# A change to a kernel

A Trainium2 kernel in raw Bass. Each change is traced through the code before it is run; then its result is given, and at the end why.

## The inputs

From the reference program:

~~~python
kernel_name = 'mk_audio_tower_d2_tok_audfeat768_r4_44afe1'
~~~

The reference program's inputs, by name, type and shape:

~~~text
x: float32 [64, 64, 192]
L0_tok_Wq: float32 [8, 16]
L0_tok_bq: float32 [8]
L0_tok_Wkv: float32 [16, 16]
L0_tok_bkv: float32 [8]
L0_attn_ln_w: float32 [192]
L0_attn_ln_b: float32 [192]
L0_attn_W_in: float32 [192, 1030]
L0_attn_conv_w: float32 [640, 1, 4]
L0_attn_conv_b: float32 [640]
L0_attn_A_log: float32 [6]
L0_attn_D: float32 [6]
L0_attn_dt_bias: float32 [6]
L0_attn_norm_w: float32 [384]
L0_attn_W_out: float32 [384, 192]
L0_ffn_w_fc: float32 [192, 6144]
L0_ffn_w_proj: float32 [6144, 192]
L0_ffn_w_gate: float32 [192, 8]
L1_attn_W_qkv: float32 [192, 576]
L1_attn_b_qkv: float32 [576]
L1_ffn_Wg: float32 [3, 192]
L1_ffn_W1: float32 [3, 192, 768]
L1_ffn_b1: float32 [3, 768]
L1_ffn_W2: float32 [3, 768, 192]
L1_ffn_b2: float32 [3, 192]
~~~

## The kernel

This version passes the check below. Parts that the changes do not touch are left out, as marked.

~~~python
from contextlib import ExitStack
import concourse.bass as bass
import numpy as np
from concourse import mybir
F32 = mybir.dt.float32
BF16 = mybir.dt.bfloat16
F32R = mybir.dt.float32r
I32 = mybir.dt.int32
U32 = mybir.dt.uint32
ALU = mybir.AluOpType
ACT = mybir.ActivationFunctionType
AX_X = mybir.AxisListType.X
P = 128
BLK = 32
D = 192
HD = 96
N_TOK = 2048
TILES = N_TOK // P
FR, FR2 = 16, 8
NH, HP = 6, 64
DI = NH * HP
DS = 128
CONV = DI + 2 * DS
KC = 4
NIN = 2 * DI + 2 * DS + NH
SB = 512
# ... lines 27 to 33 left out
def constant_table():
# ... lines 35 to 54 left out
    at, n = {}, 0
    for name, a in parts.items():
        at[name] = (n, a.shape[1])
        n += a.shape[1]
    return np.concatenate([a.astype(np.float32) for a in parts.values()], axis=1), at
PARAMS = [("bq", 1), ("bkv", 1), ("ln_w", 2), ("ln_b", 2), ("conv_w", 20), ("conv_b", 5), ("skip", 3), ("norm_w", 3),
          ("b_qk", 4), ("A_log", NH), ("dt_bias", NH), ("bq_row", P), ("b_v", D), ("wq", 64), ("wk", 64), ("wv", 64)]
def param_places():
    at, n = {}, 0
    for name, w in PARAMS:
        at[name] = (n, w)
        n += w
    return at, n
class Tile:
    def __init__(self, k, odd):
        self.k, self.odd, self.i = k, odd, k * 2 + odd
def pipelined(eng, n, stages, depth, straight=False, steps=2):
    first = depth + 1
    first += (n - first) % steps
    def step(t, turn=0):
        for lag, stage in stages:
            i = t - lag
            if 0 <= i and (i < n or not isinstance(turn, int)):
                stage(Tile(turn * (steps // 2) + i // 2, i % 2))
    if straight or first >= n:
        for t in range(n + depth - 1):
            step(t)
        return
    for t in range(first):
        step(t)
    with eng.Fori(0, (n - first) // steps) as turn:
        for t in range(first, first + steps):
            step(t, turn)
    for t in range(n, n + depth - 1):
        step(t)
def need(eng, sem, value):
    if not (isinstance(value, int) and value <= 0):
        eng.wait_ge(sem, value)
def need_alone(eng, m, *counts):
    counts = [(sem, value if isinstance(value, int) else eng.snap(value)) for sem, value in counts]
    if not all(isinstance(value, int) for _, value in counts):
        eng.wait_ge(m.loaded, 16)
    for sem, value in counts:
        need(eng, sem, value)
def after_first(eng, sem, turn, value):
    if not (isinstance(turn, int) and turn == 0):
        eng.wait_ge(sem, value)
def build(nc, dram):
    with ExitStack() as ctx:
        def sb(name, shape, dt=F32):
            return ctx.enter_context(nc.sbuf_tensor(name, shape, dt))
        m = Memory(nc, ctx, sb)
        ps = ctx.enter_context(nc.psum_tensor("psum", [P, 8, 512], F32))
        banks = [ps[:, n, :] for n in range(8)]
        with ExitStack() as early:
            s = SsmMemory(nc, early)
            with ExitStack() as inputs:
                s.hold_inputs(inputs)
                merge_frames(nc, dram, m, s, banks)
                project_in(nc, dram, m, s, banks)
# ... lines 115 to 117 left out
        with ExitStack() as late:
            w = ExpertMemory(nc, late)
            w.load(nc, dram)
            with ExitStack() as first:
                w.hold_first(nc, first)
                dispatch(nc, m, banks, 1, E1, 2 * TILES, m.pick[:, :], m.slot1, m.expert1, m.token1, T1, w)
# ... lines 124 to 127 left out
            choose_one(nc, m, banks)
            dispatch(nc, m, banks, 2, E2, TILES, m.pick2[:, :], None, m.expert2, m.token2, T2, None, m.score2, m.score_slot, m.out_row)
            experts(nc, m, ps, 2, E2, T2, m.expert2, m.token2, dram["x2"], dram["out"], [w.w1_high, w.w1_low], w.w2, w.b2, ACT.Gelu,
                    (w.w2_loaded, 32), (dram["h4"], m.score_slot, m.out_row))
class Memory:
    def __init__(self, nc, ctx, sb):
        table, at = constant_table()
# ... lines 135 to 137 left out
        self.n_early = sum(at["after"][:1])
        self.c = {n: self.const[:, a:a + w] for n, (a, w) in at.items()}
        self.p = {n: self.param[:, a:a + w] for n, (a, w) in places.items()}
        self.h = sb("h", [P, TILES, D])
        self.dt = sb("dt", [P, TILES * NH])
        self.dt_a = sb("dt_a", [P, TILES * NH])
# ... lines 144 to 146 left out
        self.w_gate = sb("w_gate", [HD, 2, E1])
        self.w_fc_low = sb("w_fc_low", [HD, E1 * 2 * HID], F32R)
        self.w_fc = self.w_fc_low[:, :].bitcast(F32)
        self.w_qkv = sb("w_qkv", [HD, 2, 3 * D])
        self.wg = sb("wg", [HD, 2, E2])
# ... lines 152 to 163 left out
        self.w_in_loaded = ctx.enter_context(nc.semaphore("w_in_loaded"))
# ... lines 165 to 170 left out
class ExpertMemory:
    def __init__(self, nc, ctx):
        self.w_proj = ctx.enter_context(nc.sbuf_tensor("w_proj", [P, E1 * HC * D], F32))
        self.w1_low = ctx.enter_context(nc.sbuf_tensor("w1_low", [HD + 1, E2 * 2 * HID], F32R))
# ... lines 175 to 184 left out
    def hold_first(self, nc, ctx):
        self.w_fc_high = ctx.enter_context(nc.sbuf_tensor("w_fc_high", [HD, E1 * 2 * HID], F32R))
    def hold_second(self, nc, ctx):
        self.w1_high = ctx.enter_context(nc.sbuf_tensor("w1_high", [HD + 1, E2 * 2 * HID], F32R))
        self.w2 = ctx.enter_context(nc.sbuf_tensor("w2", [P, E2 * HC * D], F32))
        self.b2 = ctx.enter_context(nc.sbuf_tensor("b2", [1, E2 * D], F32))
class SsmMemory:
    def __init__(self, nc, ctx):
        def sb(name, shape):
            return ctx.enter_context(nc.sbuf_tensor(name, shape, F32))
        self.nc, self.semaphores = nc, []
        self.xbc = sb("xbc", [P, 5, N_TOK])
        self.sz = sb("sz", [P, 3, N_TOK])
# ... lines 198 to 205 stand in the diff
def merge_frames(nc, dram, m, s, banks):
    with ExitStack() as ctx:
        def sb(name, shape, dt=F32):
            return ctx.enter_context(nc.sbuf_tensor(name, shape, dt))
        def sem(name):
            return s.semaphore(name)
        c, p = m.c, m.p
        G = 64
        x = s.sz[:, :, :].rearrange("p c t -> p (c t)").rearrange("p (i h d) -> p i h d", i=TILES, h=2)
        w_qk = sb("w_qk", [P, 2, G])
        wq_sc = sb("wq_scaled", [P, G])
# ... lines 217 to 232 stand in the diff
        w_in = s.xbc[0:HD, :, :].rearrange("p c t -> p (c t)")[:, 0:2 * NIN].rearrange("p (c n) -> p c n", c=2)
        st = sb("bn_sums", [P, 2, 6])
# ... lines 235 to 258 stand in the diff
            @block.sync
            def _(sp):
                sp.dma_start(m.const[:, 0:m.n_early], dram["const"][:, 0:m.n_early]).then_inc(early, 16)
                for i in range(TILES):
                    sp.dma_start(x[:, i, :, :], x_rows[i:i + 1, :, :, :].rearrange("a p h d -> (a p) h d")).then_inc(x_in[i], 16)
                sp.dma_start(m.const[:, m.n_early:], dram["const"][:, m.n_early:]).then_inc(m.loaded, 16)
                sp.dma_start(m.w_fc, dram["w_fc"]).then_inc(m.w_fc_loaded, 16)
                sp.dma_start(m.w_qkv[:, :, :], dram["w_qkv"].rearrange("(c p) n -> p c n", p=HD)).then_inc(m.w_qkv_loaded, 16)
                sp.dma_start(m.wg[:, :, :], dram["wg"].rearrange("(c p) e -> p c e", p=HD)).then_inc(m.wg_loaded, 16)
            @block.tensor
# ... lines 269 to 277 stand in the diff
                    for ch in range(3):
                        for half in range(2):
                            last = nc.tensor.matmul(ps_qk[t.odd][half * G:half * G + G, ch, :], x[:, t.i, half, ch * G:(ch + 1) * G],
                                                    w_qk[:, :, :].rearrange("p w n -> p (w n)"), start=True, stop=True)
                    last.then_inc(qk_mm, 1)
                def score(t):
                    pe.wait_ge(qk_ev, t.i + 1)
                    need(pe, s_min, t.i)
                    for ch in range(3):
                        for half in range(2):
                            at = slice(half * G, half * G + G)
                            last = nc.tensor.matmul(ps_s[at, :], qk[at, t.odd, ch, 0:G], qk[at, t.odd, ch, G:2 * G], start=ch == 0, stop=ch == 2)
                    last.then_inc(s_mm, 1)
                def turn_probs(t):
                    if t.i == 0:
                        pe.wait_ge(wv_ev, 1)
                    pe.wait_ge(p_norm, t.i + 1)
# ... lines 295 to 305 stand in the diff
                    for half in range(2):
                        last = nc.tensor.matmul(ps_o[half * G:half * G + G, :], ct[:, t.odd, half * G:half * G + G], x[:, t.i, half, :], start=True, stop=True)
# ... lines 308 to 326 stand in the diff
                act.dma_start(w_in, dram["w_in"].rearrange("(c p) n -> p c n", p=HD)).then_inc(m.w_in_loaded, 16)
                act.dma_start(m.w_out[:, :, :], dram["w_out"].rearrange("(c p) n -> p c n", p=P)).then_inc(m.w_out_loaded, 16)
                act.dma_start(m.w_gate[:, :, :], dram["w_gate"].rearrange("(c p) e -> p c e", p=HD)).then_inc(m.w_gate_loaded, 16)
                act.wait_ge(early, 16)
                act.activation(hb[:, 0:1], c["ones"][:, 0:1], ACT.Exp)
                act.wait_ge(params, 16)
                act.wait_ge(wv_mm, 1)
                act.activation(wv_t[:, :], ps_wv, ACT.Identity).then_inc(wv_ev, 1)
                def exponent(t):
                    act.wait_ge(s_min, t.i + 1)
                    need(act, p_norm, t.i - 1)
                    act.activation(pr[:, t.odd, :], s_m[:, t.odd, :], ACT.Exp, bias=least[:, t.odd:t.odd + 1], scale=-1.0,
                                   accum_out=rs[:, t.odd, 0:1]).then_inc(p_exp, 1)
                def take_probs(t):
                    act.wait_ge(pt_mm, t.i + 1)
                    need(act, c_mm, t.i - 1)
                    act.activation(pt[:, t.odd, :], ps_pt, ACT.Identity).then_inc(pt_ev, 1)
                def take_h(t):
# ... lines 345 to 363 stand in the diff
                dve.wait_ge(params, 16)
                sel = c["frame_sel"]
# ... lines 366 to 380 stand in the diff
                    nc.vector.tensor_tensor(qk[:, t.odd, :, :], ps_qk[t.odd], b_qk[:, :, :].rearrange("p w n -> p (w n)").unsqueeze(1).to_broadcast([P, 3, 2 * G]),
                                            ALU.add).then_inc(qk_ev, 1)
                def bar_and_least(t):
                    dve.wait_ge(s_mm, t.i + 1)
                    need(dve, p_exp, t.i - 1)
                    nc.vector.tensor_tensor_reduce(s_m[:, t.odd, :], ps_s, c["group_bar"], 1.0, 3e38, ALU.add, ALU.min,
                                                   least[:, t.odd:t.odd + 1]).then_inc(s_min, 1)
                def invert(t):
                    dve.wait_ge(p_exp, t.i + 1)
                    nc.vector.reciprocal(rs[:, t.odd, 1:2], rs[:, t.odd, 0:1]).then_inc(r_inv, 1)
                def normalise(t):
                    dve.wait_ge(r_inv, t.i + 1)
# ... lines 393 to 402 stand in the diff
                    nc.vector.tensor_tensor(ct[:, t.odd, :].rearrange("p (h n) -> p h n", h=2), ps_c.rearrange("p (h n) -> p h n", h=2),
                                            wq_sc[:, :].unsqueeze(1).to_broadcast([P, 2, G]), ALU.add).then_inc(c_ev, 1)
                def sum_rows(t):
                    dve.wait_ge(h_out, t.i + 1)
# ... lines 407 to 452 stand in the diff
            return ctx.enter_context(nc.sbuf_tensor(name, shape, dt))
        def sem(name):
            return s.semaphore(name)
        p = m.p
        n_dt = TILES * NH
        mag, ex, one_ex, ln1, back = (sb(n, [P, n_dt]) for n in ("dt_mag", "dt_exp", "dt_one_exp", "dt_log", "dt_back"))
        e_a = sb("exp_A", [P, NH])
        pre = sb("conv_out", [P, 5, SB])
        mag_done, exp_done, one_done, log_done, back1, back2, back3, sp_done, ea_done, a_done = (sem(n) for n in (
            "dt_mag_ready", "dt_exp_ready", "dt_one_exp_ready", "dt_log_ready", "dt_rounded", "dt_lost_ready",
            "dt_log_mended", "dt_softplus_ready", "exp_A_ready", "dt_A_ready"))
        proj, gate_out, tap3, taps, conv_silu = (sem(n) for n in ("projected", "gate_ready", "last_tap_done", "taps_done", "conv_ready"))
        chunks = [("conv", 0, 3), ("conv", 1, 4), ("gate", 0, 0), ("conv", 2, 5), ("conv", 3, 6), ("gate", 1, 1), ("conv", 4, 7), ("gate", 2, 2)]
        at = {(kind, c): n for n, (kind, c, _) in enumerate(chunks)}
        bank_of = {"conv": banks[0:5], "gate": banks[5:8]}
        with nc.Block() as block:
            @block.tensor
            def _(pe):
                def superblock(j):
                    for kind, c, ch in chunks:
                        if kind == "conv":
                            after_first(pe, taps, j, 3 * (5 * (j - 1) + c + 1))
                        else:
# ... lines 476 to 482 stand in the diff
                with pe.Fori(1, N_TOK // SB) as j:
                    superblock(j)
            @block.scalar
            def _(act):
                act.activation(e_a[:, :], p["A_log"], ACT.Exp).then_inc(ea_done, 1)
                act.wait_ge(mag_done, 1)
                act.activation(ex[:, :], mag[:, :], ACT.Exp, scale=-1.0).then_inc(exp_done, 1)
                act.wait_ge(one_done, 1)
                act.activation(ln1[:, :], one_ex[:, :], ACT.Ln).then_inc(log_done, 1)
# ... lines 492 to 494 left out
                def first_tap(j, c):
                    act.wait_ge(proj, 8 * j + at["conv", c] + 1)
                    after_first(act, conv_silu, j, 5 * (j - 1) + c + 1)
                    act.activation(pre[:, c, :], banks[c][:, :], ACT.Identity, bias=p["conv_b"][:, c:c + 1],
                                   scale=p["conv_w"][:, 4 * c + 3:4 * c + 4]).then_inc(tap3, 1)
                def silu(j, c):
                    act.wait_ge(taps, 3 * (5 * j + c + 1))
                    act.activation(s.xbc[:, c, bass.ds(j * SB, SB)], pre[:, c, :], ACT.Silu).then_inc(conv_silu, 1)
                def gate(j, c):
                    act.wait_ge(proj, 8 * j + at["gate", c] + 1)
                    act.activation(s.sz[:, c, bass.ds(j * SB, SB)], banks[5 + c][:, :], ACT.Silu).then_inc(gate_out, 1)
# ... lines 506 to 520 left out
                with act.Fori(1, N_TOK // SB) as j:
                    superblock(j)
            @block.vector
            def _(dve):
                nc.vector.scalar_tensor_tensor(mag[:, :], m.dt[:, :], -1.0, m.dt[:, :], ALU.mult, ALU.max).then_inc(mag_done, 1)
                dve.wait_ge(exp_done, 1)
                nc.vector.tensor_scalar(one_ex[:, :], ex[:, :], 1.0, None, ALU.add).then_inc(one_done, 1)
                dve.wait_ge(one_done, 1)
                nc.vector.tensor_scalar(back[:, :], one_ex[:, :], -1.0, None, ALU.add).then_inc(back1, 1)
                dve.wait_ge(back1, 1)
                nc.vector.tensor_tensor(mag[:, :], ex[:, :], back[:, :], ALU.subtract).then_inc(back2, 1)
                dve.wait_ge(back2, 1)
                dve.wait_ge(log_done, 1)
                nc.vector.tensor_tensor(one_ex[:, :], ln1[:, :], mag[:, :], ALU.add).then_inc(back3, 1)
                dve.wait_ge(back3, 1)
                nc.vector.scalar_tensor_tensor(m.dt[:, :], m.dt[:, :], 0.0, one_ex[:, :], ALU.max, ALU.add).then_inc(sp_done, 1)
                dve.wait_ge(sp_done, 1)
                dve.wait_ge(ea_done, 1)
                nc.vector.scalar_tensor_tensor(m.dt_a[:, :].rearrange("p (i h) -> p i h", h=NH), m.dt[:, :].rearrange("p (i h) -> p i h", h=NH), -1.0,
                                               e_a[:, :].unsqueeze(1).to_broadcast([P, TILES, NH]), ALU.mult, ALU.mult).then_inc(a_done, 1)
                def superblock(j):
                    for c in range(5):
                        full = pre[:, c, :].rearrange("p (b t) -> p b t", t=BLK)
                        src = banks[c][:, :].rearrange("p (b t) -> p b t", t=BLK)
                        for back_by in range(1, KC):
# ... lines 546 to 549 left out
                            nc.vector.scalar_tensor_tensor(full[:, :, back_by:], src[:, :, :BLK - back_by], p["conv_w"][:, 4 * c + 3 - back_by:4 * c + 4 - back_by],
                                                           full[:, :, back_by:], ALU.mult, ALU.add).then_inc(taps, 1)
                superblock(0)
                with dve.Fori(1, N_TOK // SB) as j:
                    superblock(j)
def state_space(nc, dram, m, s, ps):
    with ExitStack() as ctx:
        def sb(name, shape, dt=F32):
            return ctx.enter_context(nc.sbuf_tensor(name, shape, dt))
        def sem(name):
            return s.semaphore(name)
        c, p = m.c, m.p
        xb = sb("xbc_tile", [P, 2, 5, P])
        a_upto = sb("dt_a_upto", [P, 2, NH, BLK])
        ex = sb("decays", [P, 2, NH, BLK])
        gm = sb("bc_masked", [P, 2, P])
        mix = sb("mix", [P, 2, NH, 4, BLK])
# ... lines 567 to 573 left out
        mv = sb("bn_mean_var2", [P, 2, 2])
        xf = sb("xf_tile", [P, 2, D])
        xft = sb("xf_turned", [HD, 2, 2, P])
# ... lines 577 to 579 left out
        ps_d = ps[:, 0, 0:NH * BLK]
# ... lines 581 to 585 left out
        ps_u = ps[0:HD, 6, 0:256].rearrange("p (c t) -> p c t", c=2)
        ps_l = ps[:, 7, 0:E1]
        xb_in = [sem("xbc_in_even"), sem("xbc_in_odd")]
        (wo_ready, upto_done, d_mm, gx_mm, exp_done, g_done, x_done, mix_done, y_mm, xd_done, skip_done, gate_done, sq_done, sum2, sum3, q_mm, ms_done, rms_done,
         o_mm, h_done, sums, mean_var, eps_done, rstd_done, xf_done, u_mm, u_out, l_mm, l_out, top_done, ix_done, kept, picked) = (sem(n) for n in (
# ... lines 591 to 594 left out
        row_sent = [sem("xf_sent_even"), sem("xf_sent_odd")]
        def row(t, i):
            return t[:, bass.ds(i, 1), :].rearrange("p a d -> p (a d)")
        with nc.Block() as block:
            @block.sync
            def _(sp):
                def copy_tile(t):
                    need(sp, gx_mm, t.i - 1)
                    sp.dma_start(xb[:, t.odd, :, :], s.xbc[:, :, bass.ds(t.i * P, P)]).then_inc(xb_in[t.odd], 16)
                def store(t):
                    sp.wait_ge(xf_done, t.i + 1)
                    sp.dma_start(dram["x1"][bass.ds(t.i * P, P), :], xf[:, t.odd, :]).then_inc(row_sent[t.odd], 16)
                pipelined(sp, TILES, [(8, store), (0, copy_tile)], 12)
# ... lines 608 to 610 left out
            def _(pe):
# ... lines 612 to 616 left out
                    nc.tensor.matmul(ps_d, c["after"], a_upto[:, t.odd, :, :].rearrange("p h t -> p (h t)"), start=True, stop=True).then_inc(d_mm, 1)
# ... lines 618 to 622 left out
                        last = nc.tensor.transpose(ps_x[:, ch * P:(ch + 1) * P], xb[:, t.odd, ch, :], c["ident"])
# ... lines 624 to 639 left out
                def add_squares(t):
                    pe.wait_ge(sum3, t.i + 1)
                    nc.tensor.matmul(ps_q[t.odd], sqs[:, t.odd, 1, :], c["ones"][:, 0:1], start=True, stop=True).then_inc(q_mm, 1)
                def turn(t):
# ... lines 644 to 646 left out
                        last = nc.tensor.transpose(ps_u[:, ch, :], xf[:, t.odd, ch * HD:(ch + 1) * HD], c["ident"])
                    last.then_inc(u_mm, 1)
                def route(t):
                    pe.wait_ge(u_out, t.i + 1)
# ... lines 651 to 656 left out
            def _(act):
# ... lines 658 to 662 left out
                def skips(t):
                    need(act, gate_done, t.i - 1)
                    for ch in range(3):
                        act.activation(xd[:, t.odd, ch, :], s.xbc[:, ch:ch + 1, bass.ds(t.i * P, P)].rearrange("p a t -> p (a t)"), ACT.Identity,
                                       scale=p["skip"][:, ch:ch + 1]).then_inc(xd_done, 1)
# ... lines 668 to 671 left out
                def take_turned(t):
                    act.wait_ge(u_mm, t.i + 1)
                    need(act, l_mm, t.i - 1)
                    act.activation(xft[:, t.odd, :, :], ps_u, ACT.Identity).then_inc(u_out, 1)
                pipelined(act, TILES, [(2, decays), (5, squares), (9, take_turned), (3, skips)], 12)
            @block.vector
            def _(dve):
# ... lines 679 to 684 left out
                def times_dt(t):
                    need(dve, y_mm, t.i - 1)
                    nc.vector.tensor_tensor(xt[:, t.odd, :].rearrange("p (h c) -> p h c", h=NH), ps_x.rearrange("p (h c) -> p h c", h=NH),
                                            m.dt[:, bass.ds(t.i * NH, NH)].unsqueeze(2).to_broadcast([P, NH, HP]), ALU.mult).then_inc(x_done, 1)
                def mixing(t):
# ... lines 690 to 693 left out
                    nc.vector.tensor_tensor(mix[:, t.odd, :, :, :], ex[:, t.odd, :, :].unsqueeze(2).to_broadcast(wide),
                                            gm[:, t.odd, :].rearrange("p (b t) -> p b t", b=4).unsqueeze(1).to_broadcast(wide), ALU.mult).then_inc(mix_done, 1)
                def add_skip(t):
                    dve.wait_ge(y_mm, t.i + 1)
                    dve.wait_ge(xd_done, 3 * (t.i + 1))
                    nc.vector.tensor_tensor(xd[:, t.odd, :, :], xd[:, t.odd, :, :], ps_y[t.odd], ALU.add).then_inc(skip_done, 1)
                def gate(t):
# ... lines 701 to 703 left out
                    nc.vector.tensor_tensor(yg[:, t.odd, :, :], xd[:, t.odd, :, :], s.sz[:, :, bass.ds(t.i * P, P)], ALU.mult).then_inc(gate_done, 1)
                def mean_square(t):
                    dve.wait_ge(q_mm, t.i + 1)
                    need(dve, rms_done, t.i - 1)
                    nc.vector.tensor_scalar(col[:, t.odd, 0:1], ps_q[t.odd], 1.0 / DI, EPS, ALU.mult, ALU.add).then_inc(ms_done, 1)
                def residual(t):
                    dve.wait_ge(rms_done, t.i + 1)
                    need(dve, xf_done, t.i - 1)
                    nc.vector.scalar_tensor_tensor(row(m.h, t.i), ps_o[t.odd], col[:, t.odd, 1:2], row(m.h, t.i), ALU.mult, ALU.add).then_inc(h_done, 1)
                def sum_rows(t):
                    need_alone(dve, m, (h_done, t.i + 1))
                    nc.vector.bn_stats(st[:, t.odd, :], row(m.h, t.i)).then_inc(sums, 1)
                def moments(t):
                    need_alone(dve, m, (sums, t.i + 1))
                    nc.vector.bn_aggr(mv[:, t.odd, :], st[:, t.odd, :]).then_inc(mean_var, 1)
                def norm(t):
                    dve.wait_ge(rstd_done, t.i + 1)
                    need(dve, u_mm, t.i - 1)
                    need(dve, row_sent[t.odd], 16 * t.k)
                    nc.vector.tensor_scalar(xf[:, t.odd, :], row(m.h, t.i), mv[:, t.odd, 0:1], col[:, t.odd, 3:4], ALU.subtract, ALU.mult).then_inc(xf_done, 1)
# ... lines 724 to 735 left out
                def keep_top(t):
                    nc.vector.tensor_copy(m.top[:, bass.ds(t.i * 2, 2)], top[:, t.odd, 0:2]).then_inc(kept, 1)
                def keep_index(t):
                    dve.wait_ge(ix_done, t.i + 1)
                    nc.vector.tensor_copy(m.pick[:, bass.ds(t.i * 2, 2)], ix[:, t.odd, 0:2]).then_inc(picked, 1)
# ... lines 741 to 743 left out
            def _(pool):
                def spread(t):
                    need(pool, d_mm, t.i - 1)
                    nc.gpsimd.tensor_tensor(a_upto[:, t.odd, :, :], c["upto"].unsqueeze(1).to_broadcast([P, NH, BLK]),
                                            m.dt_a[:, bass.ds(t.i * NH, NH)].unsqueeze(2).to_broadcast([P, NH, BLK]), ALU.mult).then_inc(upto_done, 1)
# ... lines 749 to 752 left out
                def root_of_variance(t):
                    pool.wait_ge(mean_var, t.i + 1)
                    need(pool, xf_done, t.i - 1)
                    nc.gpsimd.tensor_tensor(col[:, t.odd, 2:3], mv[:, t.odd, 1:2], c["eps"], ALU.add).then_inc(eps_done, 1)
                    pool.wait_ge(eps_done, t.i + 1)
                    nc.gpsimd.tensor_tensor(col[:, t.odd, 3:4], col[:, t.odd, 2:3], c["minus_half"], ALU.pow).then_inc(rstd_done, 1)
                def sum_squares(t):
                    pool.wait_ge(sq_done, t.i + 1)
                    need(pool, q_mm, t.i - 1)
                    nc.gpsimd.tensor_tensor(sqs[:, t.odd, 0, :], sq[:, t.odd, 0, :], sq[:, t.odd, 1, :], ALU.add).then_inc(sum2, 1)
                    pool.wait_ge(sum2, t.i + 1)
                    nc.gpsimd.tensor_tensor(sqs[:, t.odd, 1, :], sqs[:, t.odd, 0, :], sq[:, t.odd, 2, :], ALU.add).then_inc(sum3, 1)
                pipelined(pool, TILES, [(0, spread), (5, sum_squares), (6, root_of_mean_square), (7, root_of_variance)], 12)
def dispatch(nc, m, banks, tag, n_exp, cols, pick, slot, tile_expert, tile_token, n_tiles, first=None, score=None, score_slot=None,
             out_row=None):
    with ExitStack() as ctx:
        def sb(name, shape, dt=F32):
            return ctx.enter_context(nc.sbuf_tensor(f"{name}_{tag}", shape, dt))
        def sem(name):
            return ctx.enter_context(nc.semaphore(f"{name}_{tag}"))
# ... lines 773 to 777 left out
        ones = sb("scan_ones", [P, n_exp * (cols + 1)])
# ... lines 779 to 792 left out
        parted, marked = sem("score_parted"), sem("scores_marked")
# ... lines 794 to 796 left out
        high_ready = sem("w_fc_high_ready")
# ... lines 798 to 803 left out
        picked, counted, step, gate_exp, in_tile_set, row_id_set, tile_id_set, in_row_set, tokens_mm = (sem(n) for n in (
# ... lines 805 to 808 left out
        with nc.Block() as block:
            @block.tensor
            def _(pe):
                pe.wait_ge(picked, 1)
                nc.tensor.matmul(ps_before, c["before"], one_hot[:, :, :].rearrange(flat), start=True, stop=True)
                nc.tensor.matmul(ps_count, c["ones"], one_hot[:, :, :].rearrange(flat), start=True, stop=True).then_inc(counted, 1)
# ... lines 815 to 824 left out
            def _(act):
                def times_row():
                    act.wait_ge(in_tile_set, 1)
                    act.activation(tile_id[:, :, 0, :], in_tile[:, :, :], ACT.Identity, scale=c["row_index"]).then_inc(row_id_set, 1)
                if first:
# ... lines 830 to 832 left out
                    for e in range(E1):
                        if e == 6:
                            times_row()
                        act.activation(of_expert(first.w_fc_high, e), of_expert(m.w_fc, e), ACT.Identity).then_inc(high_ready, 1)
# ... lines 837 to 851 left out
            def _(dve):
                done = [0]
                def then(ins):
                    done[0] += 1
                    ins.then_inc(step, 1)
                    dve.wait_ge(step, done[0])
# ... lines 858 to 860 left out
                nc.vector.tensor_tensor(one_hot[:, :, :], pick.unsqueeze(1).to_broadcast([P, n_exp, cols]),
                                        c["iota"][:, 0:n_exp].unsqueeze(2).to_broadcast([P, n_exp, cols]), ALU.is_equal).then_inc(picked, 1)
                then(nc.vector.memset(ones[:, :], 1.0))
                if score is not None:
                    rest = score[:, :]
                    for n in range(3):
                        nc.vector.tensor_copy(score_part[:, n, :], rest).then_inc(parted, 1)
                        if n < 2:
                            dve.wait_ge(parted, 2 * n + 1)
                            nc.vector.tensor_tensor(score_rest[:, n, :], rest, score_part[:, n, :], ALU.subtract).then_inc(parted, 1)
# ... lines 871 to 892 left out
                nc.vector.tensor_tensor(in_tile[:, :, :], tile_row[:, 0, :].unsqueeze(2).to_broadcast([P, cols, n_tiles]),
                                        c["iota"][:, 0:n_tiles].unsqueeze(1).to_broadcast([P, cols, n_tiles]), ALU.is_equal).then_inc(in_tile_set, 1)
                def mark_rows(a):
                    nc.vector.tensor_tensor(in_row[:, a:a + chunk, :], tile_row[:, 1, a:a + chunk].unsqueeze(2).to_broadcast([P, chunk, P]),
                                            c["iota"].unsqueeze(1).to_broadcast([P, chunk, P]), ALU.is_equal).then_inc(in_row_set, 1)
# ... lines 898 to 900 left out
                nc.vector.tensor_tensor(tile_id[:, :, 1, :].rearrange("p (i k) t -> p i k t", k=per_token),
                                        in_tile[:, :, :].rearrange("p (i k) t -> p i k t", k=per_token),
                                        c["iota"][:, 0:TILES].unsqueeze(2).unsqueeze(3).to_broadcast([P, TILES, per_token, n_tiles]), ALU.mult).then_inc(tile_id_set, 1)
# ... lines 904 to 931 left out
def experts(nc, m, ps, tag, n_exp, n_tiles, tile_expert, tile_token, src, dst, w_up, w_down, b_down, gelu, down_loaded, merge=None):
    kx = w_up[0].shape[0]
    groups = [(ch, x_part, w_part) for x_part, w_part in ((1, 0), (0, 1), (0, 0)) for ch in range(2)]
    with ExitStack() as ctx:
        def sb(name, shape, dt=F32):
            return ctx.enter_context(nc.sbuf_tensor(f"{name}_{tag}", shape, dt))
        def sem(name):
            return ctx.enter_context(nc.semaphore(f"{name}_{tag}"))
# ... lines 940 to 945 left out
        x_in = [sem("rows_in_even"), sem("rows_in_odd")]
        y_sent = [sem("rows_sent_even"), sem("rows_sent_odd")]
        y_scaled = sem("rows_scaled")
# ... lines 949 to 951 left out
        x_mm, x_out, x_low, up_mm, act_done, t_mm, t_out, down_mm, y_out, ones_set = (sem(n) for n in (
# ... lines 953 to 961 left out
        with nc.Block() as block:
# ... lines 963 to 972 left out
            def _(pool):
                def gather(t):
                    need(pool, x_mm, t.i - 1)
                    nc.gpsimd.indirect_dma_start(out=x[:, t.odd, :], out_offset=None, in_=src,
                                                 in_offset=bass.IndirectOffsetOnAxis(ap=tile_token[:, t.i:t.i + 1], axis=0)).then_inc(x_in[t.odd], 16)
# ... lines 978 to 986 left out
            def _(pe):
# ... lines 988 to 994 left out
                        last = nc.tensor.transpose(ps_x[:, ch, :], x[:, t.odd, ch * HD:(ch + 1) * HD], c["ident"])
# ... lines 996 to 1010 left out
                def turn_hidden(t):
                    pe.wait_ge(act_done, t.i + 1)
                    need(pe, t_out, 2 * t.i)
                    for ch in range(HC):
                        half, at = ch // 3, ch % 3
                        last = nc.tensor.transpose(ps_t[ch // 4][:, (ch % 4) * P:(ch % 4 + 1) * P], hid[:, t.odd, half, at * P:(at + 1) * P], c["ident"])
# ... lines 1017 to 1025 left out
                        nc.tensor.matmul(ps_y, c["ones"][0:1, :], b_down[0:1, bass.ds(e * D, D)], start=True, stop=False)
# ... lines 1027 to 1067 left out
def linear_attention(nc, dram, m, weights, ps):
    with ExitStack() as ctx:
        def sb(name, shape, dt=F32):
            return ctx.enter_context(nc.sbuf_tensor(name, shape, dt))
        def sem(name):
            return ctx.enter_context(nc.semaphore(name))
# ... lines 1074 to 1077 left out
        mv = sb("bn_mean_var4", [P, 2, 2, 2])
# ... lines 1079 to 1099 left out
        with nc.Block() as block:
# ... lines 1101 to 1115 left out
            def _(pool):
# ... lines 1117 to 1121 left out
                def root(t, n, known, eps_done, done, used):
# ... lines 1123 to 1203 left out
            def _(pe):
# ... lines 1205 to 1210 left out
                        last = nc.tensor.transpose(ps_t[n][:, ch, :], xn[:, t.odd, n, ch * HD:(ch + 1) * HD], c["ident"])
# ... lines 1212 to 1216 left out
                def project(t):
# ... lines 1218 to 1227 left out
                def score(t):
# ... lines 1229 to 1233 left out
                def attend(t):
# ... lines 1235 to 1245 left out
def choose_one(nc, m, banks):
    with ExitStack() as ctx:
        def sb(name, shape, dt=F32):
            return ctx.enter_context(nc.sbuf_tensor(name, shape, dt))
# ... lines 1250 to 1256 left out
        with nc.Block() as block:
# ... lines 1258 to 1265 left out
            def _(dve):
                done = [0]
# ... lines 1268 to 1329 left out
~~~

## The check

Each version is built for the chip and then run in the instruction-level simulator with its race detector on. The run must end, and the outputs must be finite and agree with the reference within bounds. A version can fail by a data race, a semaphore race, a deadlock, NaN or inf, wrong values, a read of memory that it has not written, or a refusal by the build. The simulator fills memory that was never written with NaN and refuses most reads of bytes that still belong to an earlier tile. The race detector takes semaphore waits and drains, with what follows from them, as order. Queue order serves between TensorE's matmuls and transposes, except in the row-tile case below; on another engine it does not order a compute instruction's write after an earlier compute instruction's read, whatever the distance. It also counts as data races, when nothing orders them, two engines on one PSUM bank and 32-partition quadrant, reads included; two matmuls from different row tiles of one tiling mode into one bank and quadrant; and two Pool instructions in which different Q7 cores both read or both write the same 16 partitions, the cores being counted from each operand's start partition. A wait on an engine's compute instruction covers its earlier compute instructions. Most reads of SBUF or PSUM bytes last written under another tensor's name are refused, padding included.

## Change 1, to the kernel above

~~~diff
--- before.py
+++ after.py
@@ -198,8 +198,8 @@
     def hold_inputs(self, ctx):
         def sb(name, shape):
             return ctx.enter_context(self.nc.sbuf_tensor(name, shape, F32R))
-        self.w_parts = sb("w_in_parts", [HD, 2, 2, NIN - NH])
-        self.ut_parts = sb("ut_parts", [HD, 2, 2, N_TOK])
+        self.w_parts = sb("w_in_parts", [HD + 1, 2, 2, NIN - NH])
+        self.ut_parts = sb("ut_parts", [HD + 1, 2, 2, N_TOK])
     def semaphore(self, name):
         self.semaphores.append(self.nc.alloc_semaphore(name))
         return self.semaphores[-1]
@@ -217,16 +217,13 @@
         wv_sel = sb("wv_selected", [P, G])
         wv_t = sb("wv_turned", [G, P])
         b_qk = sb("bq_negated", [P, 2, G])
-        dbkv = sb("bkv_diagonal", [G, G])
         bq_sc = sb("bq_scaled", [P, 1])
-        b_row = sb("bias_rows", [P, G])
         qk = sb("qk", [P, 2, 3, 2 * G])
         s_m = sb("scores", [P, 2, G])
         least = sb("least_score", [P, 2])
         pr = sb("exp_scores", [P, 2, G])
         rs = sb("row_sum", [P, 2, 2])
         pn = sb("probs", [P, 2, G])
-        pb = sb("probs_times_bias", [P, G])
         hb = sb("h_bias", [P, 2])
         pt = sb("probs_t", [G, 2, P])
         ct = sb("frame_mix", [P, 2, P])
@@ -235,24 +232,29 @@
         mv = sb("bn_mean_var", [P, 2, 2])
         ve = sb("var_eps", [P, 2, 2])
         root = sb("roots", [P, 2, 2])
-        hs = sb("h_scale_shift", [P, 2, 2])
+        more = sb("one_more", [P, 2])
+        shift = sb("minus_mean_times_roots", [P, 2, 2])
+        w_dt = sb("w_dt", [HD, 2, NH])
+        dt_b = sb("dt_bias_all", [P, NH])
         u = sb("normed_twice", [P, 2, D])
         ut = sb("ut_tile", [HD, 2, 2, P])
         ps_qk = [banks[o][:, 0:6 * G].rearrange("p (c n) -> p c n", c=3) for o in range(2)]
+        ps_hb, ps_row, ps_dtb = banks[4][:, P:P + 1], banks[7][0:HD + 1, :], banks[6][:, 0:NH]
         ps_s, ps_pt, ps_c, ps_o = banks[2][:, 0:G], banks[3][0:G, 0:P], banks[4][:, 0:P], banks[5][:, 0:D]
         ps_u = banks[6][0:HD, 0:256].rearrange("p (c t) -> p c t", c=2)
         ps_dt = banks[7][:, 0:NH]
-        ps_wv, ps_brow = banks[3][0:G, 0:P], banks[4][:, 0:G]
+        ps_wv = banks[3][0:G, 0:P]
         x_in = [sem(f"x_in_{i}") for i in range(TILES)]
         early, params = sem("early_constants_loaded"), sem("params_loaded")
-        w_ready, diag_ready, wv_mm, wv_ev, b_ready = sem("frame_weights_ready"), sem("bkv_diagonal_ready"), sem("wv_turned_mm"), sem("wv_turned_out"), sem("bias_rows_ready")
+        w_ready, wv_mm, wv_ev, ones_set = sem("frame_weights_ready"), sem("wv_turned_mm"), sem("wv_turned_out"), sem("ones_row_set")
+        row_mm, row_high, row_low, dtb_mm, dt_ready = sem("bias_row_product"), sem("bias_row_high"), sem("bias_row_low"), sem("dt_bias_product"), sem("dt_weights_ready")
         bsc_ready = sem("bq_scaled_ready")
         qk_mm, s_mm, pt_mm, c_mm, o_mm, u_mm, dt_mm = (sem(n) for n in (
             "qk_product", "score_product", "probs_transposed", "frame_mix_product", "h_product", "u_transposed", "dt_product"))
         qk_ev, s_min, p_exp, r_inv, p_norm, b_done, pt_ev, c_ev = (sem(n) for n in (
             "qk_out", "least_score_ready", "exp_ready", "sum_inverted", "probs_ready", "h_bias_ready", "probs_t_out", "frame_mix_out"))
-        h_out, st1, mv1, ve1, roots_done, shift, scaled, u_out, ha = (sem(n) for n in (
-            "h_ready", "sums1", "mean_var1", "var_eps1", "roots_ready", "h_shift_ready", "h_scaled", "u_ready", "h_plus_a"))
+        h_out, st1, mv1, ve1, roots_done, shift_set, u_out, ha = (sem(n) for n in (
+            "h_ready", "sums1", "mean_var1", "var_eps1", "roots_ready", "shift_ready", "u_ready", "h_plus_a"))
         ut_ev, ut_kept, ut_low, dt_out, w_high = (sem(n) for n in ("ut_out", "ut_high_ready", "ut_low_ready", "dt_out", "w_in_high_ready"))
         x_rows = dram["x"].rearrange("(i h p) d -> i p h d", h=2, p=P)
         with nc.Block() as block:
@@ -269,9 +271,7 @@
             def _(pe):
                 pe.wait_ge(early, 16)
                 pe.wait_ge(w_ready, 3)
-                nc.tensor.transpose(ps_wv, wv_sel[:, :], c["ident"])
-                pe.wait_ge(diag_ready, 1)
-                nc.tensor.matmul(ps_brow, c["ones"][0:G, :], dbkv[:, :], start=True, stop=True).then_inc(wv_mm, 1)
+                nc.tensor.transpose(ps_wv, wv_sel[:, :], c["ident"]).then_inc(wv_mm, 1)
                 def project(t):
                     pe.wait_ge(x_in[t.i], 16)
                     need(pe, qk_ev, t.i - 1)
@@ -295,11 +295,23 @@
                     need(pe, pt_ev, t.i)
                     nc.tensor.transpose(ps_pt, pn[:, t.odd, :], c["ident"]).then_inc(pt_mm, 1)
                 def mix_frames(t):
-                    if t.i == 0:
-                        pe.wait_ge(b_ready, 1)
                     pe.wait_ge(pt_ev, t.i + 1)
                     need(pe, c_ev, t.i)
-                    nc.tensor.matmul(ps_c, wv_t[:, :], pt[:, t.odd, :], start=True, stop=True).then_inc(c_mm, 1)
+                    need(pe, b_done, t.i)
+                    nc.tensor.matmul(ps_c, wv_t[:, :], pt[:, t.odd, :], start=True, stop=True)
+                    nc.tensor.matmul(ps_hb, pt[:, t.odd, :], p["bkv"][0:G, :], start=True, stop=True).then_inc(c_mm, 1)
+                def bias_row(t):
+                    if t.i == 0:
+                        pe.wait_ge(m.w_in_loaded, 16)
+                        for ch in range(2):
+                            last = nc.tensor.matmul(ps_dtb, p["ln_b"][0:HD, ch:ch + 1].to_broadcast([HD, P]), w_in[:, ch, NIN - NH:NIN], start=ch == 0, stop=ch == 1)
+                        last.then_inc(dtb_mm, 1)
+                    if t.i < 2:
+                        need(pe, row_low, t.i)
+                        for ch in range(2):
+                            last = nc.tensor.matmul(ps_row, p["ln_b"][0:HD, ch:ch + 1].to_broadcast([HD, HD + 1]), w_in[:, ch, t.i * 512:(t.i + 1) * 512],
+                                                    start=ch == 0, stop=ch == 1)
+                        last.then_inc(row_mm, 1)
                 def attend(t):
                     pe.wait_ge(c_ev, t.i + 1)
                     need(pe, h_out, t.i)
@@ -308,19 +320,22 @@
                     last.then_inc(o_mm, 1)
                 def turn_u(t):
                     pe.wait_ge(u_out, t.i + 1)
-                    need(pe, ut_kept, 2 * t.i)
+                    need(pe, ut_low, t.i)
+                    need(pe, ut_ev, t.i)
+                    if t.i == 0:
+                        pe.wait_ge(dt_ready, 3)
                     for ch in range(2):
                         last = nc.tensor.transpose(ps_u[:, ch, :], u[:, t.odd, ch * HD:(ch + 1) * HD], c["ident"])
                     last.then_inc(u_mm, 1)
                 def steps(t):
                     if t.i == 0:
-                        pe.wait_ge(m.w_in_loaded, 16)
-                    pe.wait_ge(ut_ev, 2 * (t.i + 1))
+                        pe.wait_ge(row_low, 2)
+                    pe.wait_ge(ut_ev, t.i + 1)
                     need(pe, dt_out, t.i)
                     for ch in range(2):
-                        last = nc.tensor.matmul(ps_dt, ut[:, t.odd, ch, :], w_in[:, ch, NIN - NH:NIN], start=ch == 0, stop=ch == 1)
+                        last = nc.tensor.matmul(ps_dt, ut[:, t.odd, ch, :], w_dt[:, ch, :], start=ch == 0, stop=ch == 1)
                     last.then_inc(dt_mm, 1)
-                pipelined(pe, TILES, [(3, mix_frames), (6, turn_u), (7, steps), (1, score), (0, project), (2, turn_probs), (3, attend)], 8, straight=True)
+                pipelined(pe, TILES, [(3, mix_frames), (6, turn_u), (7, steps), (1, score), (0, project), (2, turn_probs), (3, attend), (4, bias_row)], 8, straight=True)
             @block.scalar
             def _(act):
                 act.dma_start(m.param[:, :], dram["param"]).then_inc(params, 16)
@@ -345,19 +360,29 @@
                     act.wait_ge(o_mm, t.i + 1)
                     act.wait_ge(b_done, t.i + 1)
                     act.activation(m.h[:, t.i, :], ps_o, ACT.Identity, bias=hb[:, t.odd:t.odd + 1]).then_inc(h_out, 1)
+                def norm(t):
+                    act.wait_ge(shift_set, 2 * (t.i + 1))
+                    need(act, u_mm, t.i - 1)
+                    act.activation(u[:, t.odd, :], m.h[:, t.i, :], ACT.Identity, bias=shift[:, t.odd, 1:2], scale=root[:, t.odd, 1:2]).then_inc(u_out, 1)
+                def add_normed(t):
+                    act.wait_ge(u_out, t.i + 1)
+                    act.activation(m.h[:, t.i, :], m.h[:, t.i, :], ACT.Identity, bias=shift[:, t.odd, 0:1], scale=more[:, t.odd:t.odd + 1]).then_inc(ha, 1)
                 def take_u(t):
                     act.wait_ge(u_mm, t.i + 1)
                     need(act, dt_mm, t.i - 1)
-                    need(act, ut_low, t.i - 1)
-                    for to, done in ((ut[:, t.odd, :, :], ut_ev), (s.ut_parts[:, 0, :, t.i * P:(t.i + 1) * P], ut_kept)):
-                        for ch in range(2):
-                            act.activation(to[:, ch, :], ps_u[:, ch, :], ACT.Identity, bias=p["ln_b"][0:HD, ch:ch + 1],
-                                           scale=p["ln_w"][0:HD, ch:ch + 1]).then_inc(done, 1)
+                    act.activation(ut[:, t.odd, :, :], ps_u, ACT.Identity).then_inc(ut_ev, 1)
+                    act.activation(s.ut_parts[0:HD, 0, :, t.i * P:(t.i + 1) * P], ps_u, ACT.Identity).then_inc(ut_kept, 1)
                 def w_in_high(t):
-                    if t.i == 2:
+                    if t.i == 0:
                         act.wait_ge(m.w_in_loaded, 16)
-                        act.activation(s.w_parts[:, 0, :, :], w_in[:, :, 0:NIN - NH], ACT.Identity).then_inc(w_high, 1)
-                pipelined(act, TILES, [(6, take_u), (1, exponent), (2, take_probs), (3, take_h), (7, w_in_high)], 8, straight=True)
+                    if t.i < 4:
+                        ch, at = t.i // 2, slice(t.i % 2 * 512, t.i % 2 * 512 + 512)
+                        act.activation(s.w_parts[0:HD, 0, ch, at], w_in[:, ch, at], ACT.Identity, scale=p["ln_w"][0:HD, ch:ch + 1]).then_inc(w_high, 1)
+                def row_high_part(t):
+                    if t.i < 2:
+                        act.wait_ge(row_mm, t.i + 1)
+                        act.activation(s.w_parts[HD:HD + 1, 0, 0, t.i * 512:(t.i + 1) * 512], ps_row[HD:HD + 1, :], ACT.Identity).then_inc(row_high, 1)
+                pipelined(act, TILES, [(5, norm), (5, add_normed), (6, take_u), (1, exponent), (2, take_probs), (3, take_h), (2, w_in_high), (4, row_high_part)], 8, straight=True)
             @block.vector
             def _(dve):
                 dve.wait_ge(early, 16)
@@ -366,15 +391,11 @@
                 nc.vector.scalar_tensor_tensor(w_qk[:, 0, :], p["wq"], -SC, sel, ALU.mult, ALU.mult).then_inc(w_ready, 1)
                 nc.vector.tensor_tensor(w_qk[:, 1, :], p["wk"], sel, ALU.mult).then_inc(w_ready, 1)
                 nc.vector.tensor_tensor(wv_sel[:, :], p["wv"], sel, ALU.mult).then_inc(w_ready, 1)
-                nc.vector.tensor_scalar(dbkv[:, :], c["ident"][0:G, 0:G], p["bkv"][0:G, :], None, ALU.mult).then_inc(diag_ready, 1)
                 nc.vector.tensor_scalar(b_qk[:, 0, :], p["bq_row"][:, 0:G], -SC, None, ALU.mult).then_inc(bsc_ready, 1)
                 nc.vector.memset(b_qk[:, 1, :], 0.0).then_inc(bsc_ready, 1)
                 nc.vector.scalar_tensor_tensor(wq_sc[:, :], p["wq"], SC, sel, ALU.mult, ALU.mult)
                 nc.vector.tensor_scalar(bq_sc[:, :], p["bq"], SC, None, ALU.mult).then_inc(bsc_ready, 1)
                 dve.wait_ge(bsc_ready, 3)
-                dve.wait_ge(wv_mm, 1)
-                nc.vector.tensor_scalar(b_row[:, :], ps_brow, bq_sc[:, 0:1], None, ALU.add).then_inc(b_ready, 1)
-                dve.wait_ge(b_ready, 1)
                 def take_qk(t):
                     dve.wait_ge(qk_mm, t.i + 1)
                     need(dve, s_mm, t.i - 1)
@@ -393,10 +414,9 @@
                     need(dve, pt_mm, t.i - 1)
                     nc.vector.tensor_scalar(pn[:, t.odd, :], pr[:, t.odd, :], rs[:, t.odd, 1:2], None, ALU.mult).then_inc(p_norm, 1)
                 def bias_of_h(t):
-                    dve.wait_ge(p_norm, t.i + 1)
-                    need(dve, b_done, t.i)
+                    dve.wait_ge(c_mm, t.i + 1)
                     need(dve, h_out, t.i - 1)
-                    nc.vector.tensor_tensor_reduce(pb[:, :], pn[:, t.odd, :], b_row[:, :], 1.0, 0.0, ALU.mult, ALU.add, hb[:, t.odd:t.odd + 1]).then_inc(b_done, 1)
+                    nc.vector.tensor_tensor(hb[:, t.odd:t.odd + 1], ps_hb, bq_sc[:, :], ALU.add).then_inc(b_done, 1)
                 def take_mix(t):
                     dve.wait_ge(c_mm, t.i + 1)
                     need(dve, o_mm, t.i - 1)
@@ -407,46 +427,53 @@
                     nc.vector.bn_stats(st[:, t.odd, :], m.h[:, t.i, :]).then_inc(st1, 1)
                 def moments(t):
                     dve.wait_ge(st1, t.i + 1)
-                    need(dve, u_out, t.i - 1)
-                    need(dve, shift, 2 * (t.i - 1))
+                    need(dve, shift_set, 2 * (t.i - 1))
                     nc.vector.bn_aggr(mv[:, t.odd, :], st[:, t.odd, :]).then_inc(mv1, 1)
-                def norm(t):
-                    dve.wait_ge(roots_done, t.i + 1)
-                    need(dve, u_mm, t.i - 1)
-                    nc.vector.tensor_scalar(u[:, t.odd, :], m.h[:, t.i, :], mv[:, t.odd, 0:1], root[:, t.odd, 1:2], ALU.subtract, ALU.mult).then_inc(u_out, 1)
+                def low_part(t):
+                    dve.wait_ge(ut_kept, t.i + 1)
+                    at = slice(t.i * P, (t.i + 1) * P)
+                    nc.vector.tensor_tensor(s.ut_parts[0:HD, 1, :, at], ps_u, s.ut_parts[0:HD, 0, :, at], ALU.subtract).then_inc(ut_low, 1)
                 def take_dt(t):
                     dve.wait_ge(dt_mm, t.i + 1)
-                    nc.vector.tensor_tensor(m.dt[:, t.i * NH:(t.i + 1) * NH], ps_dt, p["dt_bias"], ALU.add).then_inc(dt_out, 1)
+                    nc.vector.tensor_tensor(m.dt[:, t.i * NH:(t.i + 1) * NH], ps_dt, dt_b[:, :], ALU.add).then_inc(dt_out, 1)
                 def w_in_low(t):
-                    if t.i == 3:
-                        dve.wait_ge(w_high, 1)
-                        nc.vector.tensor_tensor(s.w_parts[:, 1, :, :], w_in[:, :, 0:NIN - NH], s.w_parts[:, 0, :, :], ALU.subtract)
-                pipelined(dve, TILES, [(3, take_mix), (5, norm), (4, sum_rows), (1, bar_and_least), (4, moments), (0, take_qk), (1, invert), (7, take_dt),
-                                       (1, normalise), (1, bias_of_h), (7, w_in_low)], 8, straight=True)
+                    if t.i == 0:
+                        dve.wait_ge(m.w_in_loaded, 16)
+                        for ch in range(2):
+                            nc.vector.tensor_scalar(w_dt[:, ch, :], w_in[:, ch, NIN - NH:NIN], p["ln_w"][0:HD, ch:ch + 1], None, ALU.mult).then_inc(dt_ready, 1)
+                    if t.i < 4:
+                        ch, at = t.i // 2, slice(t.i % 2 * 512, t.i % 2 * 512 + 512)
+                        dve.wait_ge(w_high, t.i + 1)
+                        nc.vector.scalar_tensor_tensor(s.w_parts[0:HD, 1, ch, at], w_in[:, ch, at], p["ln_w"][0:HD, ch:ch + 1], s.w_parts[0:HD, 0, ch, at], ALU.mult, ALU.subtract)
+                def row_low_part(t):
+                    if t.i == 0:
+                        dve.wait_ge(dtb_mm, 1)
+                        nc.vector.tensor_tensor(dt_b[:, :], ps_dtb, p["dt_bias"], ALU.add).then_inc(dt_ready, 1)
+                    if t.i < 2:
+                        dve.wait_ge(row_high, t.i + 1)
+                        at = slice(t.i * 512, (t.i + 1) * 512)
+                        nc.vector.tensor_tensor(s.w_parts[HD:HD + 1, 1, 0, at], ps_row[HD:HD + 1, :], s.w_parts[HD:HD + 1, 0, 0, at], ALU.subtract).then_inc(row_low, 1)
+                pipelined(dve, TILES, [(3, take_mix), (3, bias_of_h), (4, sum_rows), (1, bar_and_least), (4, moments), (6, low_part), (7, take_dt), (0, take_qk), (1, invert),
+                                       (1, normalise), (3, w_in_low), (4, row_low_part)], 8, straight=True)
+                dve.wait_ge(ones_set, 1)
                 dve.wait_ge(m.loaded, 16)
             @block.gpsimd
             def _(pool):
+                nc.gpsimd.memset(s.ut_parts[HD:HD + 1, 0, 0, :].bitcast(F32), 1.0).then_inc(ones_set, 1)
+                pool.wait_ge(ones_set, 1)
                 pool.wait_ge(early, 16)
-                def low_part(t):
-                    pool.wait_ge(ut_kept, 2 * (t.i + 1))
-                    at = slice(t.i * P, (t.i + 1) * P)
-                    nc.gpsimd.tensor_tensor(s.ut_parts[:, 1, :, at], ut[:, t.odd, :, :], s.ut_parts[:, 0, :, at], ALU.subtract).then_inc(ut_low, 1)
                 def roots(t):
                     pool.wait_ge(mv1, t.i + 1)
                     need(pool, u_out, t.i - 1)
+                    need(pool, ha, t.i - 1)
                     nc.gpsimd.tensor_scalar(ve[:, t.odd, 0:1], mv[:, t.odd, 1:2], EPS, None, ALU.add).then_inc(ve1, 1)
                     nc.gpsimd.tensor_scalar(ve[:, t.odd, 1:2], mv[:, t.odd, 1:2], 1.0 + EPS, EPS * EPS, ALU.mult, ALU.add).then_inc(ve1, 1)
                     pool.wait_ge(ve1, 2 * (t.i + 1))
                     nc.gpsimd.tensor_tensor(root[:, t.odd, :], ve[:, t.odd, :], c["minus_half"].to_broadcast([P, 2]), ALU.pow).then_inc(roots_done, 1)
                     pool.wait_ge(roots_done, t.i + 1)
-                    need(pool, ha, t.i - 1)
-                    nc.gpsimd.tensor_scalar(hs[:, t.odd, 0:1], root[:, t.odd, 0:1], 1.0, None, ALU.add).then_inc(shift, 1)
-                    nc.gpsimd.tensor_scalar(hs[:, t.odd, 1:2], mv[:, t.odd, 0:1], root[:, t.odd, 0:1], None, ALU.mult).then_inc(shift, 1)
-                def add_normed(t):
-                    pool.wait_ge(u_out, t.i + 1)
-                    pool.wait_ge(shift, 2 * (t.i + 1))
-                    nc.gpsimd.tensor_scalar(m.h[:, t.i, :], m.h[:, t.i, :], hs[:, t.odd, 0:1], hs[:, t.odd, 1:2], ALU.mult, ALU.subtract).then_inc(ha, 1)
-                pipelined(pool, TILES, [(5, add_normed), (6, low_part), (4, roots)], 8, straight=True)
+                    nc.gpsimd.tensor_scalar(shift[:, t.odd, :], root[:, t.odd, :], mv[:, t.odd, 0:1], -1.0, ALU.mult, ALU.mult).then_inc(shift_set, 1)
+                    nc.gpsimd.tensor_scalar(more[:, t.odd:t.odd + 1], root[:, t.odd, 0:1], 1.0, None, ALU.add).then_inc(shift_set, 1)
+                pipelined(pool, TILES, [(4, roots)], 8, straight=True)
 def project_in(nc, dram, m, s, banks):
     with ExitStack() as ctx:
         def sb(name, shape, dt=F32):
@@ -476,7 +503,8 @@
                             after_first(pe, gate_out, j, 3 * (j - 1) + c + 1)
                         terms = [(half, w, u) for w, u in ((0, 1), (1, 0), (0, 0)) for half in range(2)]
                         for half, w, u in terms:
-                            last = nc.tensor.matmul(bank_of[kind][c][:, :], s.w_parts[:, w, half, ch * P:(ch + 1) * P], s.ut_parts[:, u, half, bass.ds(j * SB, SB)],
+                            k = HD + 1 if half == 0 and u == 0 else HD
+                            last = nc.tensor.matmul(bank_of[kind][c][:, :], s.w_parts[0:k, w, half, ch * P:(ch + 1) * P], s.ut_parts[0:k, u, half, bass.ds(j * SB, SB)],
                                                     start=(half, w, u) == terms[0], stop=(half, w, u) == terms[-1])
                         last.then_inc(proj, 1)
                 superblock(0)
~~~

### Trace

1. The hunks.
- `hold_inputs`: `w_parts` and `ut_parts` grow to `HD + 1` = 97 partitions, F32R.
- Buffers: `dbkv`, `b_row`, `pb`, `hs` go; `more`, `shift`, `w_dt`, `dt_b` come.
- PSUM: `ps_hb` = bank 4 column 128, `ps_row` = bank 7 partitions 0:97, `ps_dtb` = bank 6 columns 0:6. New semaphores `ones_set`, `row_mm`, `row_high`, `row_low`, `dtb_mm`, `dt_ready`, `shift_set`.
- PE: the `ps_brow` matmul goes, `mix_frames` adds the `ps_hb` matmul, `bias_row` is new, and the waits of `turn_u` and `steps` change.
- ACT: `norm` and `add_normed` move here, `take_u` is unscaled, `w_in_high` runs in four pieces, `row_high_part` is new.
- - DVE: `bias_of_h` reads `ps_hb`, `low_part` moves here and reads `ps_u`, `w_in_low` changes, `row_low_part` is new, new stage order.
- Pool: memset of row 96 of `ut_parts`, and `roots` writes `shift` and `more`.
- `project_in`: K = 97 for `half == 0 and u == 0`.

2. Space. The extra partition costs no bytes per partition. The removed buffers (about 780 B) exceed the added ones (about 100 B).

3. Schedule. Every engine runs steps 0..22 and handles tile t − lag. Can the waits form a cycle? Step 4:
- PE: `mix_frames(1)` needs `b_done` 1 (DVE step 3); then `attend(1)`; `bias_row(0)` needs only `w_in_loaded`.
- DVE: `moments(0)`, `w_in_low(1)` (`w_high` 2, ACT step 3), `row_low_part(0)` (`row_high` 1, ACT step 4, after PE `bias_row(0)`).

Step 5: `bias_row(1)` needs `row_low` 1 from DVE step 4. ACT `norm(0)` needs `shift_set` 2 from Pool, which needs `mv1` 1 from DVE step 4.

Step 6: `turn_u(0)` needs `dt_ready` 3 (two from `w_in_low(0)`, one from `row_low_part(0)`) and `u_out` 1. DVE `low_part(0)` needs `ut_kept` 1 from ACT `take_u(0)`, which follows `norm(1)` (`mv1` 2, DVE step 5). PE `score` comes after `turn_u` and needs `qk_ev` from an earlier DVE step.

Step 7: `turn_u(1)` needs `ut_low` 1 and `steps(0)` needs `row_low` 2. Last trip, step 22: `steps(15)` needs `ut_ev` 16 and `dt_out` 15. Every wait points to an earlier position, so no cycle.

4. Bank 4. Do PE and DVE overlap? `c_mm` is on the second matmul, and the Trainium skill, page "TensorE: Matmul & The Clock Gate", states that matmuls complete in program order. Both readers (`take_mix`, `bias_of_h`) are DVE, behind `c_mm`. The next write waits for `c_ev` t.i and `b_done` t.i. The second `start=True` clears bits only, and no group is open. Both matmuls use rows 0:64, one row tile. Ordered.

5. Bank 6.
- `ps_dtb` is read in `row_low_part(0)`, and `turn_u(0)` waits for `dt_ready` 3 before overwriting it.
- ACT and DVE both read `ps_u`. DVE waits on `ut_kept` t.i+1, which comes from ACT's last read.
- ACT's next read follows `u_mm` t.i+2, which follows `ut_low` t.i+1.
- `ut_low` implies `ut_kept`, so PE's overwrite is also behind ACT's second read.

No collision remains.

6. Bank 7. PE writes `ps_row`, ACT reads it after `row_mm`, and DVE reads it after `row_high`. `bias_row(1)` waits for `row_low` 1 and `steps(0)` for `row_low` 2. ACT's second read follows `row_mm` 2, hence DVE's first read. The slices 0:512 and 512:1024 equal `NIN - NH` = 1030 − 6 = 1024. Partition 96 starts a quadrant. The chain is complete.

7. SBUF hazards.
- `m.h`: `add_normed(t)` overwrites it after `u_out` t.i+1. The DVE `bn_stats` read is covered through `st1`, `mv1`, `shift_set` and `norm`.
- `shift`, `more`, `root`: `roots(t)` waits for `u_out` and `ha` t.i−1, the readers of tile t−2.
- `mv`: `moments` waits for `shift_set` 2(t.i−1), which covers all Pool reads of tile t−2.
- `ve`: guarded by `roots_done`.
- `hb`: `h_out` t.i−1 guards it. The warm-up write `hb[:, 0:1]` precedes `pt_ev`, hence `c_mm`.
- `ut`: `dt_mm` t.i−1 guards it, and Pool no longer reads it.
- `dt_b` in `take_dt`: reached through `dt_mm` and PE's `dt_ready` 3 wait.
- The Pool memset on partition 96 is closed off from the next Pool instruction by `pool.wait_ge(ones_set, 1)`.

8. Who writes row 96 before `project_in`? K = 97 occurs for terms (half 0, w 1, u 0) and (half 0, w 0, u 0). These read `w_parts[96, 1, 0]` (`row_low_part`), `w_parts[96, 0, 0]` (`row_high_part`) and `ut_parts[96, 0, 0]` (memset). All are written under their own names over the full width. Row 96 of the other slices is never read.

9. Values.
- The projection is u·(ln_w·W) + ln_b·W, and the ones row adds the high and low parts of the bias row once each.
- dt = u·`w_dt` + ln_b·W_dt + `dt_bias`, as before.
- `norm` gives h·root1 − mean·root1.
- `add_normed` gives h·(1 + root0) − mean·root0, the old `hs` form.
- hb: the old value was Σ pn·(bkv + bq_sc); the new one is Σ pn·bkv + bq_sc, equal since the probabilities sum to 1.
- `low_part` subtracts the rounded high part from the same unscaled `ps_u`.

The arithmetic agrees.

10. Operand legality.
- `bias_of_h` and `low_part` each take one PSUM input. In `row_low_part`, PSUM and SBUF inputs both start at partition 96.
- Is the stationary operand of `bias_row` legal? `p["ln_b"][0:HD, ch:ch + 1].to_broadcast([HD, P])` is an fp32 weight with column step 0, and the second form has 97 columns. The partition step is intact. The Trainium skill does not say whether a step of 0 is accepted for weights, so this stays open as a risk of refusal.
- Is the ones row a legal F32R operand? `memset(s.ut_parts[HD:HD + 1, 0, 0, :].bitcast(F32), 1.0)` writes F32 bytes that a matmul then consumes as F32R. The other producers of these tensors write F32R through an engine, which is the rounding that the high/low split relies on. `w_fc_low` is loaded through a similar bitcast, but the lines that prepare it for matmul are left out. The value 1.0 is exact, and the Trainium skill does not say that the build checks the producer's dtype. This is a second open risk.
- The `ps_hb` matmul has one fp32 output column at a 4-byte-aligned address, the shape of the printed `ps_q` matmul. It is legal by the one-bank and alignment rules of the Trainium skill, page "PSUM — Partial Sum Buffer".

11. Weighing. No race, cycle, unwritten read or wrong value follows from the printed lines. The riskiest new access is the shared read of `ps_u` by ACT and DVE, closed by `dve.wait_ge(ut_kept, t.i + 1)` and `need(pe, ut_low, t.i)`. The two build risks of step 10 would be met first if real, but neither is shown by a printed line. The forecast is a pass, with a refusal by the build as the main alternative.

Verdict before the run: it passes the check (chance of passing: 62 in 100).

### Result

The version passed the check. It also gave the right result on a Trainium2 chip.

## Why change 1 passed

A near version failed with a data race:

~~~text
PsumBankConflict: PSUM bank conflict (core 0): DVE READ(psum) and the earlier Activation READ(psum) both use PSUM bank 6, partitions 0-31, and nothing orders them: the earlier instruction is Activation instruction #30 and engine DVE is only synchronized with Activation instructions through #29.
Prior Instruction I-733 : ACT Activation out=[dt.float32@ut_tile_set:[[512, 96], [1, 256]]] in=[dt.float32@psum_set+3072:[[4096, 96], [1, 256]], 0, 1, 0] func=ActivationFunctionType.Identity  update:S[ut_out]++1
[cut]
~~~

From that version to this one:

~~~diff
--- before.py
+++ after.py
@@ -370,7 +370,7 @@
                 def take_u(t):
                     act.wait_ge(u_mm, t.i + 1)
-                    act.activation(s.ut_parts[0:HD, 0, :, t.i * P:(t.i + 1) * P], ps_u, ACT.Identity).then_inc(ut_kept, 1)
                     need(act, dt_mm, t.i - 1)
                     act.activation(ut[:, t.odd, :, :], ps_u, ACT.Identity).then_inc(ut_ev, 1)
+                    act.activation(s.ut_parts[0:HD, 0, :, t.i * P:(t.i + 1) * P], ps_u, ACT.Identity).then_inc(ut_kept, 1)
                 def w_in_high(t):
                     if t.i == 0:
~~~

The change moves `low_part` to DVE and makes it read `ps_u` in PSUM bank 6, which ACT also reads twice in `take_u`. The Trainium skill, page "PSUM — Partial Sum Buffer", states that two engines on one bank and quadrant collide, reads included, with wrong data for the readers; the check counts the same.

DVE's guard against ACT's reads of the same tile is `dve.wait_ge(ut_kept, t.i + 1)`. It suffices because `.then_inc(ut_kept, 1)` stands on the last of ACT's two reads, and by the check's rule a wait on an engine's compute instruction covers its earlier compute instructions. ACT's next reads follow `u_mm`, which follows `need(pe, ut_low, t.i)`.

In the near version the `ut_kept` activation came first and the copy into `ut` second. The wait then released DVE while that copy could still read bank 6. The message matches: the prior instruction I-733 writes `ut_tile`, increments `ut_out` (the name of `ut_ev`), and reads PSUM at offset 3072 = 6 × 512. It is Activation #30, and DVE is synchronized only through #29, likely the `ut_kept` activation. The DVE instruction is cut from the message; it is likely the `tensor_tensor` of `low_part`. A chip run of the near version: not run.

Before the change Pool's `low_part` read `ut` in SBUF, so in `merge_frames` ACT was the only reader of bank 6.

The trace in hindsight. Step 5 decided it: "DVE waits on `ut_kept` t.i+1, which comes from ACT's last read" is the order that the near version reverses. Step 11 named that access and that wait.

The result settles both doubts of step 10 for this version: the build accepted the broadcast `ln_b` weights with column step 0 and the memset of the ones row through `.bitcast(F32)`, and the chip gave the right result. The `w_fc_low` comparison in step 10 rested on left-out lines, as the trace said. The meaning given to the old `hb` in step 9 fits the printed code.

To carry over. When a change adds a second engine as reader of a PSUM bank, check that the wait it stands behind covers the other engine's last access before it to that bank and quadrant, directly or through what follows from it, and that the other engine's next access is ordered after it.
